# A change to a kernel

A Trainium2 kernel in raw Bass. Each change is traced through the code before it is run; then its result is given, and at the end why.

## The inputs

The reference program's inputs, by name, type and shape:

~~~text
x: float32 [1, 128, 256]
ctx_1024: float32 [1, 12544, 256]
mask_BxS2_ff1: float32 [1, 12544]
mask_BxSxS2_bk0: bool [1, 128, 12544]
L0_xattn_gamma_x: float32 [256]
L0_xattn_beta_x: float32 [256]
L0_xattn_gamma_l: float32 [256]
L0_xattn_beta_l: float32 [256]
L0_xattn_Wq: float32 [256, 512]
L0_xattn_Wkv: float32 [256, 1024]
L0_xattn_Wo: float32 [512, 256]
L0_attn_W_in: float32 [1024, 256]
L0_attn_conv_w: float32 [512, 1, 4]
L0_attn_conv_b: float32 [512]
L0_attn_A_log: float32 [512, 16]
L0_attn_D: float32 [512]
L0_attn_W_out: float32 [256, 512]
L0_ffn_shared_w1: float32 [256, 1024]
L0_ffn_shared_b1: float32 [1024]
L0_ffn_shared_w2: float32 [1024, 256]
L0_ffn_shared_b2: float32 [256]
L0_ffn_router_w: float32 [256, 8]
L0_ffn_router_b: float32 [8]
L0_ffn_exp_w1: float32 [8, 256, 1024]
L0_ffn_exp_b1: float32 [8, 1024]
L0_ffn_exp_w2: float32 [8, 1024, 256]
L0_ffn_exp_b2: float32 [8, 256]
L1_xattn_wq: float32 [256, 256]
L1_xattn_bq: float32 [256]
L1_xattn_wk: float32 [256, 256]
L1_xattn_bk: float32 [256]
L1_xattn_wv: float32 [256, 256]
L1_xattn_bv: float32 [256]
L1_attn_time_mix_k: float32 [1, 1, 256]
L1_attn_time_mix_v: float32 [1, 1, 256]
L1_attn_time_mix_r: float32 [1, 1, 256]
L1_attn_time_mix_g: float32 [1, 1, 256]
L1_attn_time_decay: float32 [16]
L1_attn_time_faaaa: float32 [16]
L1_attn_W_r: float32 [256, 256]
L1_attn_W_k: float32 [256, 256]
L1_attn_W_v: float32 [256, 256]
L1_attn_W_g: float32 [256, 256]
L1_attn_W_o: float32 [256, 256]
L1_attn_ln_w: float32 [256]
L1_attn_ln_b: float32 [256]
L1_ffn_W1: float32 [8, 256, 1024]
L1_ffn_b1: float32 [8, 1024]
L1_ffn_W2: float32 [8, 1024, 256]
L1_ffn_b2: float32 [8, 256]
L1_ffn_Wr: float32 [256, 8]
L1_ffn_br: float32 [8]
L2_xattn_ln_g: float32 [256]
L2_xattn_ln_b: float32 [256]
L2_xattn_w_in: float32 [1024, 256]
L2_xattn_wp_w1: float32 [128, 256]
L2_xattn_wp_b1: float32 [128]
L2_xattn_wp_ln_g: float32 [128]
L2_xattn_wp_ln_b: float32 [128]
L2_xattn_wp_w2: float32 [3, 128]
L2_xattn_wp_b2: float32 [3]
L2_xattn_w_out: float32 [256, 1024]
L2_xattn_b_out: float32 [256]
L2_attn_W_in: float32 [256, 1024]
L2_attn_W_conv: float32 [512, 1, 4]
L2_attn_b_conv: float32 [512]
L2_attn_W_xproj: float32 [512, 48]
L2_attn_W_dt: float32 [16, 512]
L2_attn_b_dt: float32 [512]
L2_attn_A_log: float32 [512, 16]
L2_attn_D: float32 [512]
L2_attn_W_out: float32 [512, 256]
L2_ffn_w1: float32 [256, 128]
L2_ffn_b1: float32 [128]
L2_ffn_w2: float32 [128, 8]
L2_ffn_b2: float32 [8]
L2_ffn_expert_W: float32 [8, 256, 256]
L2_ffn_expert_b: float32 [8, 256]
L3_attn_Wq: float32 [256, 256]
L3_attn_bq: float32 [256]
L3_attn_Wk: float32 [256, 256]
L3_attn_bk: float32 [256]
L3_attn_Wv: float32 [256, 256]
L3_attn_bv: float32 [256]
L3_ffn_W1: float32 [8, 256, 1024]
L3_ffn_b1: float32 [8, 1024]
L3_ffn_W2: float32 [8, 1024, 256]
L3_ffn_b2: float32 [8, 256]
~~~

## The kernel

This version passes the check below. Parts that the changes do not touch are left out, as marked.

~~~python
from contextlib import ExitStack
import numpy as np
import concourse.bass as bass
from concourse import mybir
P = 128
DIM = 256
DC = DIM // P
BANK = 512
EPS = 1e-5
ALU = mybir.AluOpType
ACT = mybir.ActivationFunctionType
AX = mybir.AxisListType
# ... lines 13 to 16 left out
TILES = 7
CHUNK = TILES * P
# ... lines 19 to 29 left out
class Stage:
# ... lines 31 to 36 left out
    def sb(self, name, shape, dt=F32):
        return self.memory.enter_context(self.nc.sbuf_tensor(f"{self.name}_{name}", shape, dt))
    def psum(self, name, banks=1):
        shape = [P, BANK] if banks == 1 else [P, banks, BANK]
        return self.memory.enter_context(self.nc.psum_tensor(f"{self.name}_{name}", shape, F32))
# ... lines 42 to 49 left out
    def __exit__(self, *e):
        if e[0] is None:
            engines = (self.nc.sync, self.nc.gpsimd, self.nc.scalar, self.nc.vector)
            for n, numbers in enumerate(runs_of(s.num for s in self.sems.values())):
# ... lines 54 to 59 left out
    S.unstarted = []
def after(eng, sem, n):
    eng.wait_ge(sem, n + 1)
# ... lines 63 to 83 left out
def norm_vector(dve, link, S, tag, x, xn, w, rows=P):
# ... lines 85 to 92 left out
def norm_scalar(act, S, tag, w, rows=P):
    act.wait_ge(S.sem(tag + "_var"), 1)
    act.activation(w[:rows, 9:10], w[:rows, 8:9], ACT.Sqrt).then_inc(S.sem(tag + "_std"), 1)
def turn_tensor(pe, S, tag, xn, ps, ident, ready=None):
# ... lines 97 to 127 left out
        self.S, self.pairs, self.depth = Stage(nc, name + "w"), pairs, depth
# ... lines 129 to 134 left out
        S, k = self.S, e % self.depth
# ... lines 136 to 158 left out
        S, k, last = self.S, e % self.depth, None
# ... lines 160 to 168 left out
        S, last = self.S, None
# ... lines 170 to 176 left out
        S, k, last = self.S, e % self.depth, None
# ... lines 178 to 187 left out
        self.S = Stage(nc, name)
# ... lines 189 to 200 left out
def l3_attn(nc, A, R):
    H, HD = 16, 16
# ... lines 203 to 210 left out
        pt, pqk, pv = S.psum("pt"), S.psum("pqk"), S.psum("pv")
# ... lines 212 to 254 left out
def l3_ffn(nc, A, R):
    E, FF = 8, 1024
    FC = FF // P
    LIM = 24
    X = R.experts
    with Stage(nc, "l3f") as S:
        b1 = S.sb("b1", [P, E, FC])
# ... lines 262 to 269 left out
        pt, pm = S.psum("pt"), S.psum("pm")
        ph = [S.psum(f"ph{b}", 2) for b in range(2)]
        py = [S.psum(f"py{b}") for b in range(2)]
        with S.nc.Block() as block:
# ... lines 274 to 277 left out
            def _(dve):
# ... lines 279 to 282 left out
                dve.tensor_copy(b1[:, :, :], pm[:, 0:E * FC].rearrange("p (e f) -> p e f", e=E)).then_inc(
# ... lines 284 to 315 left out
            def _(act):
                norm_scalar(act, S, "n", nw)
                act.wait_ge(S.sem("b1_ready"), 1)
                for e in range(E):
                    X.activate(act, e, hT[e % 2], ph[e % 2], ACT.Relu, lambda f: b1[:, e, f:f + 1])
# ... lines 321 to 342 left out
class KeyStats:
# ... lines 344 to 347 left out
    def __init__(self, nc, S, A, R, mem, rows):
        def sb(name, shape, dt=F32):
            return mem.enter_context(nc.sbuf_tensor(f"{S.name}_stats_{name}", shape, dt))
        self.total, self.minus = [sb(n, [P, R.keys // P]) for n in ("total", "minus")]
        self.junk = [sb(f"junk{t}", [P, DIM]) for t in range(self.BY_SCALAR)]
        self.S, self.R, self.M = S, R, R.keys // CHUNK
# ... lines 354 to 398 left out
        at = self.pieces[k]
# ... lines 400 to 414 left out
        at = self.pieces[k]
# ... lines 416 to 418 left out
        at = self.pieces[k]
# ... lines 420 to 422 left out
        at = self.pieces[k]
# ... lines 424 to 431 left out
        at = self.pieces[k]
# ... lines 433 to 437 left out
        self.S = S
# ... lines 439 to 456 left out
def rotated_keys(nc, S, A, R, qb, w_k, bias_k, other, top, chunks, seed, loads):
# ... lines 458 to 464 left out
    with ExitStack() as mem:
        def sb(name, shape, dt=F32):
            return mem.enter_context(nc.sbuf_tensor(f"{S.name}_max_{name}", shape, dt))
        def ps(name, banks=1):
            shape = [P, BANK] if banks == 1 else [P, banks, BANK]
            return mem.enter_context(nc.psum_tensor(f"{S.name}_max_{name}", shape, F32))
# ... lines 471 to 482 left out
        with nc.Block() as block:
# ... lines 484 to 623 left out
            def _(pe):
# ... lines 625 to 642 left out
                def scores(b, i, p):
# ... lines 644 to 655 left out
                def both(ahead, now):
                    block_of_keys(*ahead, 0)
                    scores(*now, 0)
                    other_keys(*ahead, 0)
                    block_of_keys(*ahead, 1)
                    scores(*now, 1)
                    other_keys(*ahead, 1)
                def score_all(b, i):
                    scores(b, i, 0)
                    scores(b, i, 1)
# ... lines 666 to 692 left out
def parts_to_rows(eng, rows, parts, which, sem):
    for n, s in enumerate(which):
# ... lines 695 to 714 left out
        self.S, self.rows, self.qT, self.copies = S, rows, qT, copies
# ... lines 716 to 740 left out
class KeyChunks:
    def __init__(self, nc, S, A, R, mem, heads, kc, kt_src, v_src, project, masks):
        def sb(name, shape, dt=F32):
            return mem.enter_context(nc.sbuf_tensor(f"{S.name}_att_{name}", shape, dt))
        self.S, self.masks, self.wide = S, masks, heads == 8
# ... lines 746 to 768 left out
def attend(nc, S, R, heads, per_chunk, q, chunks, w_v, bias_v, top, masks, O, sums, last_tile=None, side=None):
# ... lines 770 to 777 left out
    with mem:
        def sb(name, shape, dt=F32):
            return mem.enter_context(nc.sbuf_tensor(f"{S.name}_att_{name}", shape, dt))
# ... lines 781 to 784 left out
        pt = [sb(f"pt{b}", [P, 8, P]) for b in range(2)]
# ... lines 786 to 808 left out
        def weighed(i, t, o):
            if wide or o:
                return sem(f"weighed{t % 2}"), i * vuses + t // 2
            return sem("weighed_first"), i * per_body + t
        def weighed_before(i, t, o):
            if wide or o == 0:
                return weighed(i, t, o)
            return sem(f"weighed{(t + 1) % 2}"), i * vuses + (t + 1) // 2
        with nc.Block() as block:
            @block.sync
            def _(sp):
# ... lines 820 to 826 left out
                with sp.Fori(0, steps - 1) as i:
                    for b in range(2):
                        side.load(sp, 2 * i + b + 1)
                        done, n = weighed(i, TILES * (b + 1) - 1, octets - 1)
# ... lines 831 to 843 left out
            def _(dve):
# ... lines 845 to 862 left out
                def subtract(i, t):
                    u, j = octet_counts(i, t, 0)
                    after(dve, sem(f"scores{u}"), j + 1)
                    after(dve, *weighed(i, t, 0))
# ... lines 867 to 875 left out
                def tile(i, t):
# ... lines 877 to 883 left out
                    after(dve, sem(f"weighed{vb}"), j)
# ... lines 885 to 923 left out
            def _(act):
                def exps(i, t, o):
# ... lines 926 to 930 left out
                    after(act, sem(f"scores{u}"), j + 1)
# ... lines 932 to 954 left out
            def _(pe):
# ... lines 956 to 971 left out
                def scores(i, t, o, keys=None):
# ... lines 973 to 999 left out
                    last.then_inc(sem(f"scores{u}"), 1)
                def weigh(i, t, o, vals=None):
                    u, j = octet_counts(i, t, o)
                    vb, jv = tile_counts(i, t)
                    after(pe, sem(f"probs{u}"), j + 1)
                    if vals is None:
                        after(pe, sem(f"v{vb}"), jv + 1)
                    vv = v[vb] if vals is None else vals
                    for k in range(8):
                        h = 8 * o + k
                        if wide:
                            out = O[64 * (h % 2):64 * (h % 2) + vd, (h // 2) * P:(h // 2 + 1) * P]
                            lhs = vv[:, h, :]
                        else:
                            out = O[32 * (h % 4):32 * (h % 4) + vd + 1, (h // 4) * P:(h // 4 + 1) * P]
                            lhs = vv[:, h, :]
                        last = pe.matmul(out, lhs, pt[u][:, h // 2 + 4 * (h % 2) if wide else k, :], start=False, stop=False, skip_group_check=True)
                    done, n = weighed(i, t, o)
                    last.then_inc(done, 1)
# ... lines 1019 to 1028 left out
                def start(i, t, o, last_body):
                    scores(i, t, o)
                    if project and o == 0:
                        if t + 1 < per_body:
                            values(i, t + 1)
                        elif not last_body:
                            values(i + 1, 0)
                def body(i, last_body):
                    for n, (t, o) in enumerate(order):
                        if n + 1 < len(order):
                            start(i, *order[n + 1], last_body)
                        elif not last_body:
                            start(i + 1, *order[0], False)
                        weigh(i, t, o)
                if project:
                    values(0, 0)
                start(0, 0, 0, steps == 1)
                clear()
                if wide:
                    pe.wait_ge(S.sem("tops"), 1)
                if steps > 1:
                    with pe.Fori(0, steps - 1) as i:
                        body(i, False)
                body(steps - 1, True)
                if last_tile:
                    scores(steps, 0, 0, keys=last_tile[0])
                    weigh(steps, 0, 0, vals=last_tile[1])
            @block.gpsimd
            def _(pool):
# ... lines 1058 to 1066 stand in the diff
            return mem.enter_context(nc.sbuf_tensor(f"{S.name}_side_{name}", shape, dt))
        self.S, self.per_chunk = S, 2 if halves else 1
        if spare is None:
            self.xin, self.rest = sb("xin", [P, DC, CHUNK]), sb("rest", [P, DC, CHUNK])
            self.kp = [sb(f"kp{b}", [P, 3, DC, CHUNK], BF16) for b in range(self.per_chunk)]
        else:
            self.xin, self.rest, part = spare.room_for_splitting()
            self.kp = [part]
        self.kf = self.xin
        self.src = (A["ctxT"].rearrange("(c p) k -> c p k", p=P) if src is None else src).rearrange(
            "c p (n k) -> n p c k", k=CHUNK)
        self.dst = R.KS.rearrange("c p (n k) -> n p c k", k=CHUNK)
    def sem(self, n):
        return self.S.counted("side_" + n)
    def load(self, sp, m):
        after(sp, self.sem("rest"), self.per_chunk * m)
        sp.sem_inc(self.S.sem("side_begun"), 1)
        sp.dma_start(self.xin[:, :, :], self.src[bass.ds(m, 1)].squeeze(0)).then_inc(self.sem("xin"), 16)
    def spill(self, sp, i, b):
        m = 2 * i + b
        after(sp, self.sem("low"), self.per_chunk * (m + 1))
        sp.sem_inc(self.S.sem("side_begun"), 1)
        sp.dma_start(self.dst[bass.ds(m, 1)].squeeze(0), self.parts(b).rearrange(
            "p s c k -> p (s c) k")).then_inc(self.sem(f"spilled{b}"), 16)
# ... lines 1091 to 1143 left out
class Heads16:
    def __init__(self, nc, S, A, R, masks):
        self.nc, self.S, self.A, self.R, self.keyed = nc, S, A, R, masks == "key"
        first = R.first
        self.high, self.kt = [first.high], [first.kt]
        if self.keyed:
# ... lines 1150 to 1157 left out
        self.v_src = A["ctxT"].rearrange("(c p) (n k) -> n p c k", p=P, k=CHUNK) if self.keyed else A["ctx"].rearrange(
            "(n t p) d -> n p t d", t=TILES, p=P)
    def allocate(self, mem, q_rows, proj):
        nc, S = self.nc, self.S
        def sb(name, shape, dt=F32):
            return mem.enter_context(nc.sbuf_tensor(f"{S.name}_{name}", shape, dt))
        self.q_rows, self.proj = q_rows, proj
        self.high.append(sb("high1", [P, DC, CHUNK], BF16))
        self.vin.append(sb("vin1", [P, DC, CHUNK] if self.keyed else [P, TILES, DIM]))
        self.kt.append(sb("kt1", [STACK + 3, 16, CHUNK], BF16))
        if self.keyed:
# ... lines 1169 to 1173 left out
        self.ring = [mem.enter_context(nc.psum_tensor(f"{S.name}_ring{u}", [P, BANK], F32)) for u in range(3)]
# ... lines 1175 to 1185 left out
    def load_mask(self, sp, i, b):
        src = self.mask_src[bass.ds(i * 2 + b, 1)].squeeze(0)
        if self.keyed:
# ... lines 1189 to 1197 left out
    def load_first(self, sp):
        self.load_high(sp, 0, 0)
        if self.keyed:
# ... lines 1201 to 1204 left out
    def run(self, lead, q, qb, qb_turned, O, bias):
        nc, S, R, keyed, sem, q_rows = self.nc, self.S, self.R, self.keyed, self.sem, self.q_rows
        H = 16
        C = R.keys // CHUNK
        steps = C // 2
# ... lines 1210 to 1212 left out
        def ahead(i, b, n):
            return i + (b + n) // 2, (b + n) % 2
        def exists(i, b, n):
            return not isinstance(i, int) or 2 * i + b + n < C
        def bodies(eng, body, unrolled=False):
            if unrolled:
                for i in range(steps - 1):
                    body(i, 0)
                    body(i, 1)
            else:
                with eng.Fori(0, steps - 1) as i:
                    body(i, 0)
                    body(i, 1)
            body(steps - 1, 0)
            body(steps - 1, 1)
        def ring_items(more):
            items = []
            for j in range(PAIRS):
                items += [("quad", 2 * j), ("quad", 2 * j + 1)]
                if keyed and j % 2 == 0 and j // 2 + 1 < TILES:
                    items.append(("values", j // 2 + 1))
                elif keyed and j % 2 == 0 and more:
                    items.append(("values", 0))
                if not keyed and j == TOP_PAIR and more:
                    items.append(("top", 0))
                if j == FACTOR_PAIR and more:
                    items.append(("factors", 0))
            return items
        full, short = ring_items(True), ring_items(False)
# ... lines 1242 to 1257 stand in the diff
            topT, parts = sb("topT", [H, P]), sb("top_parts", [H, 3, P], BF16)
# ... lines 1259 to 1265 stand in the diff
            with nc.Block() as block:
                @block.sync
                def _(sp):
                    def top_to_rows(i, b):
                        m = 2 * i + b
                        after(sp, sem("split"), m + 1)
                        if not isinstance(m, int) or m:
                            after(sp, sem(f"rows{1 - b}"), (i + b) * 16)
                        sp.dma_start(rows_dram.rearrange("n h q -> h n q"), parts[:, :, :]).then_inc(
                            sem("rows_out"), 16)
                        after(sp, sem("rows_out"), (m + 1) * 16)
                        sp.dma_start(q_rows[b][STACK:STACK + 3].rearrange("n h q -> n (h q)"),
                                     rows_dram.rearrange("n h q -> n (h q)")).then_inc(sem(f"rows{b}"), 16)
                    lead.sync(sp)
                    self.ones_rows(sp, 1)
                    top_to_rows(0, 0)
                    q.second_copy(sp)
                    lead.last_sync(sp)
                    def body(i, b):
                        m = 2 * i + b
                        i1, b1 = ahead(i, b, 1)
                        i2, b2 = ahead(i, b, 2)
                        if exists(i, b, 2):
                            after(sp, sem("max_read"), units * (m + 1))
                            sp.sem_inc(S.sem("high_begun"), 1)
                            self.load_high(sp, i2, b2)
                            self.load_mask(sp, i2, b2)
                        if exists(i, b, 1):
                            if keyed:
                                after(sp, filled, N * m + full.index(("values", TILES - 1)) + 1)
                            else:
# ... lines 1297 to 1303 stand in the diff
                    bodies(sp, body)
                @block.vector
                def _(dve):
                    lead.vector(dve)
                    dve.wait_ge(S.sem("constants"), 7)
                    def mask_bias(i, b):
                        after(dve, sem(f"mq{b}"), (i + 1) * 16)
                        dve.tensor_scalar(mrow[b][:, :], self.mq[b][:, :], -1.0, MASK_BIG, ALU.add,
                                          ALU.mult).then_inc(sem(f"mrow{b}"), 1)
                    def mask_tiles(i, b):
                        after(dve, sem(f"mrow{b}"), i + 1)
                        dve.tensor_copy(self.mtile[b][:, :], mrow[b][:, :]).then_inc(sem(f"mtile{b}"), 1)
                    def maximum(i, b, x):
                        m = 2 * i + b
                        if x == 0:
                            after(dve, sem(f"mrow{b}"), (i + 1) * 16 if keyed else i + 1)
                            after(dve, sem("max_read"), units * m)
                            if not isinstance(m, int) or m > 1:
                                after(dve, sem("gap"), m - 1)
                        after(dve, sem(f"maxima{x % 2}"), units // 2 * m + x // 2 + 1)
                        dve.sem_inc(S.sem("max_begun"), 1)
                        dve.tensor_tensor_reduce(junk[x % 2][:, :, :], pm[x % 2][:, :, 0:SPLIT],
                                                 mrow[b][:, :].rearrange("p (s k) -> p s k", s=2), 1.0,
                                                 top[1 - b][:, x:x + 1], ALU.add, ALU.max,
                                                 top[b][:, x:x + 1]).then_inc(sem("max_read"), 1)
                    def split_top(i, b, count):
                        m = 2 * i + b
                        k = 0
                        def link(ins):
                            nonlocal k
                            k += 1
                            ins.then_inc(sem("split_link"), 1)
                            after(dve, sem("split_link"), m * 5 + k)
                        after(dve, sem("rows_out"), m * 16)
                        after(dve, taken, count)
                        for n in range(3):
                            link(dve.tensor_copy(parts[:, n, :], topT[:, :]))
                            if n < 2:
                                link(dve.tensor_tensor(topT[:, :], topT[:, :], parts[:, n, :], ALU.subtract))
                        dve.sem_inc(sem("split"), 1)
                    if not keyed:
                        mask_bias(0, 0)
                    for x in range(units):
                        maximum(0, 0, x)
                    split_top(0, 0, N - first + 1)
                    if not keyed:
                        mask_tiles(0, 0)
                        mask_bias(0, 1)
                    for x in range(AHEAD_UNITS):
                        maximum(0, 1, x)
                    dve.wait_ge(S.sem("zeroed"), 1)
# ... lines 1355 to 1380 stand in the diff
                        dve.wait_ge(S.sem("late_loads"), lead.late.total)
                        link(dve.tensor_tensor(R.x[:, :], R.x[:, :], bias[:, :], ALU.add))
                    dve.wait_ge(S.sem("o_turned"), 1)
                    rows = ring[0][:, :].rearrange("p (h f) -> p h f", f=32)
                    link(dve.reciprocal(rec[:, :], rows[:, :, 16]))
                    link(dve.tensor_tensor(out[:, :, :], rows[:, :, 0:16],
                                           rec[:, :].unsqueeze(2).broadcast_to([P, H, 16]), ALU.mult))
                    dve.tensor_tensor(R.x[:, :], R.x[:, :], out[:, :, :].rearrange("p h d -> p (h d)"), ALU.add)
                @block.scalar
                def _(act):
                    lead.scalar(act)
                    q.queue(act)
                    act.sem_inc(taken, N - first + 1)
                    def quad(i, b, n, at):
                        m = 2 * i + b
# ... lines 1396 to 1402 stand in the diff
                                                 bias=R.mask_col[:, bass.ds(m * TILES + n // 4, 1)])
                        else:
                            ins = act.activation(into, scores, ACT.Exp)
                        ins.then_inc(taken, 1)
                    def values(b, t, bank):
                        return act.activation(v[b][:, t, :, 0:16], bank[:, 0:DIM].rearrange("p (h d) -> p h d", h=H),
                                              ACT.Copy)
                    def top_rows(bank):
                        act.activation(topT[:, :], bank[0:H, top_at:top_at + P], ACT.Copy, scale=-1.0).then_inc(
                            taken, 1)
                    after(act, filled, N - first + 1)
                    top_rows(ring[(N - first) % 3])
                    if keyed:
                        after(act, filled, N)
                        values(0, 0, ring[(N - 1) % 3]).then_inc(taken, 1)
                    def body(i, b):
                        m = 2 * i + b
                        i1, b1 = ahead(i, b, 1)
                        for at, (kind, n) in enumerate(full if exists(i, b, 1) else short):
                            if kind == "quad":
                                quad(i, b, n, at)
                            if kind == "quad" and n == 2 * FACTOR_PAIR - 3 and exists(i, b, 1):
                                after(act, sem("gap"), m + 1)
                                act.activation(fac[:, :, :], gap[:, :].unsqueeze(2).broadcast_to([P, H, 32]),
                                               ACT.Exp).then_inc(sem("fac"), 1)
                            if kind != "quad":
                                after(act, filled, N * (m + 1) + at + 1)
                            if kind == "values":
                                copied = values(b if n else b1, n, ring[at % 3])
                            has_top = exists(i, b, 1) and (kind == "top" or (kind == "values" and n == TOP_PAIR // 2 + 1))
                            if has_top:
                                after(act, sem("split"), m + 1)
                                top_rows(ring[at % 3])
                            elif kind == "values":
                                copied.then_inc(taken, 1)
                            if kind == "factors":
                                after(act, sem("rescaled"), m + 1)
                                act.activation(F[:, :], ring[at % 3][:, :], ACT.Copy).then_inc(taken, 1)
                    act.activation(fac[:, 0, 0:1], R.ident[:, 0:1], ACT.Exp)
                    bodies(act, body)
                @block.tensor
# ... lines 1444 to 1450 stand in the diff
                        if t == 0:
                            after(pe, sem(f"vin{b}"), (i + 1) * 16)
                        for d in range(DC):
                            last = pe.matmul(bank[:, 0:DIM], vin[b][:, d, t * P:(t + 1) * P], w_v[:, d, :],
                                             start=(d == 0), stop=(d == DC - 1))
                        return last
                    def max_unit(i, b, x):
                        m = 2 * i + b
                        if x == 0:
                            after(pe, sem(f"high{b}"), (i + 1) * 48)
                        if not isinstance(m, int) or units * m + x > 1:
                            after(pe, sem("max_read"), units * m + x - 1)
                        c, g = x // 8, x % 8 // 2
                        for side, stationary in enumerate((qb, qb_turned)):
                            at = (32 * g + 64 * side) % P
                            last = pe.matmul(pm[x % 2][:, side, 0:SPLIT], stationary[c][at:at + 32, x % 8, :],
                                             high[b][at:at + 32, c, side * SPLIT:(side + 1) * SPLIT], start=True,
                                             stop=True)
                        last.then_inc(sem(f"maxima{x % 2}"), 1)
                    def turn_top(i, b, bank):
                        after(pe, sem("max_read"), units * (2 * i + b + 1))
                        return pe.transpose(bank[0:H, top_at:top_at + P], top[b][:, :], R.ident[:, :])
                    def spread_factors(bank):
                        for g in range(4):
                            last = pe.matmul(bank[:, g * P:(g + 1) * P],
                                             fac[:, 4 * g:4 * g + 4, :].rearrange("p h d -> p (h d)"),
                                             R.ident[:, :], start=True, stop=True)
                        return last
                    def quad(i, b, n, bank):
                        t = n // 4
                        for k in range(4):
                            h = 4 * (n % 4) + k
                            last = pe.matmul(bank[:, k * P:(k + 1) * P], kt[b][:, h, t * P:(t + 1) * P],
                                             q_rows[b][:, h, :], start=(k == 0), stop=(keyed and k == 3),
                                             skip_group_check=True)
                        if not keyed:
                            last = pe.matmul(bank[:, :].rearrange("p (k q) -> p k q", q=P),
                                             self.mtile[b][:, t * P:(t + 1) * P],
                                             R.ident16[:, :].unsqueeze(1).broadcast_to([P, 4, P]), start=False,
                                             stop=True, skip_group_check=True)
                        return last
                    def group(i, b, j):
                        m = 2 * i + b
                        i1, b1 = ahead(i, b, 1)
                        at = place(i, b, ("quad", 2 * j))
                        items = full if exists(i, b, 1) else short
                        if j == 0:
                            after(pe, sem(f"kt{b}"), (i + 1) * 16 * len(PARTS_OF_K))
# ... lines 1499 to 1506 stand in the diff
                            kind, n = items[at]
                            bank = ring[at % 3]
                            after(pe, taken, N * (m + 1) + at - 2)
                            if kind == "values":
                                last = value_unit(i if n else i1, b if n else b1, n, bank)
                            if exists(i, b, 1) and (kind == "top" or (kind == "values" and n == TOP_PAIR // 2 + 1)):
                                last = turn_top(i1, b1, bank)
                            if kind == "factors":
                                after(pe, sem("fac"), m + 1)
                                last = spread_factors(bank)
                            last.then_inc(filled, 1)
                            at += 1
                    def weigh(i, b, j):
                        m = 2 * i + b
                        after(pe, taken, N * (m + 1) + place(i, b, ("quad", 2 * j + 1)) + 1)
                        if j == 0:
                            if not keyed:
                                after(pe, sem(f"v{b}"), i + 1)
                            after(pe, sem("rescaled"), m + 1)
# ... lines 1526 to 1532 stand in the diff
                    for x in range(units):
                        if x == units // 2:
                            pe.wait_ge(S.sem("masked_q"), 2)
                            pe.wait_ge(S.sem("queries_last"), 2)
                        max_unit(0, 0, x)
                    turn_top(0, 0, ring[(N - first) % 3]).then_inc(filled, 1)
                    if keyed:
                        pe.wait_ge(S.sem("late_loads"), lead.late.total)
                        value_unit(0, 0, 0, ring[(N - 1) % 3]).then_inc(filled, 1)
                    for x in range(AHEAD_UNITS // 2):
                        max_unit(0, 1, x)
# ... lines 1544 to 1562 stand in the diff
                        last = pe.transpose(ring[0][:, n * P:(n + 1) * P], o_sb[:, n, :], R.ident[:, :])
                    last.then_inc(S.sem("o_turned"), 1)
                @block.gpsimd
                def _(pool):
                    start_counts(pool, S)
                    pool.memset(zl[:, :], 0.0).then_inc(S.sem("constants"), 1)
                    pool.memset(zr[:, :], 0.0).then_inc(S.sem("constants"), 1)
                    for b in range(2):
                        pool.memset(v[b][:, :, :, 16:17], 1.0).then_inc(S.sem("constants"), 1)
                        pool.memset(top[b][:, :], -3.0e38).then_inc(S.sem("constants"), 1)
                    pool.memset(F[:, :], 1.0).then_inc(S.sem("constants"), 1)
                    lead.gpsimd_first(pool)
                    q.gpsimd(pool)
                    lead.gpsimd(pool)
                    if not keyed:
                        def copy_values(i, b):
                            after(pool, sem(f"vin{b}"), (i + 1) * 16)
                            pool.sem_inc(S.sem("copy_begun"), 1)
                            pool.tensor_copy(v[b][:, :, :, 0:16], vin[b][:, :, :].rearrange(
                                "p t (h d) -> p t h d", h=H)).then_inc(sem(f"v{b}"), 1)
                        copy_values(0, 0)
                        def body(i, b):
                            if exists(i, b, 1):
                                after(pool, weighed, PAIRS * (2 * i + b) + 1)
                                copy_values(*ahead(i, b, 1))
                        bodies(pool, body)
def l3_xattn(nc, A, R):
    H = 16
    R.ahead = AheadWeights(nc, "l3aw", [
        ("w", [P, DC, 3 * DIM], [((slice(None), slice(None), slice(n * DIM, (n + 1) * DIM)), by_rows(A[f"L3_attn_{name}"]))
                                 for n, name in enumerate(("Wq", "Wk", "Wv"))]),
        ("bias", [P, 3 * DIM], [((slice(None), slice(n * DIM, (n + 1) * DIM)), A[f"L3_attn_{name}"].partition_broadcast(P))
                                for n, name in enumerate(("bq", "bk", "bv"))])])
    with R.heads_last.S as S:
        xn, nw = S.sb("xn", [P, DIM]), S.sb("nw", [P, 16])
        qb = [S.sb(f"qb{c}", [P, 8, P], BF16) for c in range(DC)]
        qb_turned = [S.sb(f"qb_turned{c}", [P, 8, P], BF16) for c in range(DC)]
        hm = S.sb("hm", [P, 8])
        R.ident16 = S.sb("ident16", [P, P], BF16)
        qT = S.sb("qT", [P, DC * P])
        q_rows = [S.sb(f"q_rows{b}", [STACK + 3, 16, P], BF16) for b in range(2)]
        O = S.psum("O")
        with ExitStack() as keep:
            heads = R.heads_last
            heads.allocate(keep, q_rows, None)
            q = QueryRows(nc, S, keep, q_rows, qT, 1)
            pt = heads.ring[0]
            class Lead:
                def sync(self, sp):
                    sp.dma_start(hm[:, :], A["c_head16"]).then_inc(S.sem("hm"), 16)
# ... lines 1613 to 1658 left out
def l1_xattn(nc, A, R):
    H = 16
    R.folded = FoldedKeys(nc, A, R.first.vin)
    R.early = DecayWeights(nc, A)
    with R.heads.S as S:
# ... lines 1664 to 1676 left out
        pt, pq, _ = heads.ring
        loads = Loads(S.sem("loads"))
        class Lead:
            def __init__(self):
                self.late = Loads(S.sem("late_loads"))
            def sync(self, sp):
# ... lines 1683 to 1688 left out
                self.late(sp.dma_start(w[:, 1, :, :], by_rows(A["L1_xattn_wv"])))
                self.late(sp.dma_start(bv[:, :], A["L1_xattn_bv"].partition_broadcast(P)))
# ... lines 1691 to 1722 left out
def l0_xattn(nc, A, R):
    H, HD, KC = 8, 64, 4
    INNER = H * HD
    R.ahead = AheadWeights(nc, "l0aw", [("w_in", [P, DC, 1024], [(slice(None), by_rows(A["L0_attn_W_in"]))])])
    with Stage(nc, "l0x") as S:
# ... lines 1728 to 1737 left out
        with ExitStack() as mem:
            def sb(name, shape, dt=F32):
                return mem.enter_context(nc.sbuf_tensor(f"l0x_{name}", shape, dt))
# ... lines 1741 to 1913 left out
        with ExitStack() as mem:
            def sb(name, shape, dt=F32):
                return mem.enter_context(nc.sbuf_tensor(f"l0x_{name}", shape, dt))
            ones = sb("ones", [P, P])
            rec = sb("rec", [P, KC, P])
# ... lines 1919 to 1922 left out
            with nc.Block() as block:
# ... lines 1924 to 1928 left out
                def _(dve):
# ... lines 1930 to 1932 left out
                    link(dve.reciprocal(rec[:, :, :], pr[:, :].rearrange("p (s q) -> p s q", s=KC)))
                    dve.tensor_tensor(oT[:, :, :], O[:, :].rearrange("p (s q) -> p s q", s=KC), rec[:, :, :],
# ... lines 1935 to 1957 left out
def l2_xattn(nc, A, R):
    H, HD = 8, 128
    W = H * HD
# ... lines 1961 to 1965 left out
    with Stage(nc, "l2x") as S:
# ... lines 1967 to 1972 left out
        b1, lg, lb = S.sb("b1", [H, HD]), S.sb("lg", [H, HD]), S.sb("lb", [H, HD])
# ... lines 1974 to 1981 left out
        small, late = Loads(S.sem("small_loads")), Loads(S.sem("late_loads"))
        with ExitStack() as mem:
            def sb(name, shape, dt=F32):
                return mem.enter_context(nc.sbuf_tensor(f"l2x_{name}", shape, dt))
# ... lines 1986 to 2024 left out
            with nc.Block() as block:
                @block.sync
                def _(sp):
# ... lines 2028 to 2043 left out
                    small(sp.dma_start(b1[:, :], A["L2_xattn_wp_b1"].partition_broadcast(H)))
# ... lines 2045 to 2058 left out
                    late(sp.dma_start(wo, by_rows(A["L2_xattn_w_out"])))
# ... lines 2060 to 2068 left out
                def _(dve):
# ... lines 2070 to 2154 left out
                    link(dve.tensor_tensor(h1[:, :], h1_out, b1[:, :], ALU.add))
# ... lines 2156 to 2234 left out
                def _(pe):
# ... lines 2236 to 2319 left out
                    pe.wait_ge(S.sem("late_loads"), late.total)
# ... lines 2321 to 2418 left out
        pt, pi, pg, po = S.psum("pt"), S.psum("pi"), S.psum("pg"), S.psum("po")
        pd, py = S.psum("pd"), S.psum("py")
# ... lines 2421 to 2578 left out
    R.ahead = AheadWeights(nc, "l2aw", [("w_in", [P, DC, 1024], [(slice(None), by_rows(A["L2_attn_W_in"]))])])
# ... lines 2580 to 2582 left out
class DecayWeights:
    def __init__(self, nc, A):
        self.S, self.A, self.H = Stage(nc, "l1a"), A, 16
        S = self.S
# ... lines 2587 to 2599 left out
    def load_weights(self, sp):
        A, loads = self.A, self.loads
        for n, name in enumerate(("r", "k", "v", "g")):
# ... lines 2603 to 2610 left out
        S = self.S
# ... lines 2612 to 2618 left out
        S = self.S
# ... lines 2620 to 2622 left out
        S, H = self.S, self.H
# ... lines 2624 to 2634 left out
def l1_attn(nc, A, R):
    H, HD = 16, 16
    E = R.early
    S = E.S
    with ExitStack() as banks:
        def psum(name, count=1):
            shape = [P, BANK] if count == 1 else [P, count, BANK]
            return banks.enter_context(nc.psum_tensor(f"l1a_{name}", shape, F32))
# ... lines 2643 to 2651 left out
        pt, prk, pvg, po = psum("pt"), psum("prk"), psum("pvg"), psum("po")
# ... lines 2653 to 2770 left out
def l0_ffn(nc, A, R):
    E, FF = 8, 1024
    FC = FF // P
    X = R.experts
    with Stage(nc, "l0f") as S:
        b1 = S.sb("b1", [P, E + 1, FC])
# ... lines 2777 to 2783 left out
        pt, pm = S.psum("pt"), S.psum("pm")
        ph = [S.psum(f"ph{b}", 2) for b in range(2)]
        py = [S.psum(f"py{b}") for b in range(2)]
        with S.nc.Block() as block:
# ... lines 2788 to 2792 left out
            def _(dve):
# ... lines 2794 to 2798 left out
                dve.tensor_copy(b1[:, :, :], pm[:, 0:(E + 1) * FC].rearrange("p (e f) -> p e f", f=FC)).then_inc(
# ... lines 2800 to 2828 left out
            def _(act):
# ... lines 2830 to 2832 left out
                for e in range(E + 1):
                    X.activate(act, e, hT[e % 2], ph[e % 2], ACT.Gelu, lambda f: b1[:, (e + E) % (E + 1), f:f + 1])
# ... lines 2835 to 2859 left out
class FoldedKeys:
    W = 1024
    def __init__(self, nc, A, room):
        self.S, self.A = Stage(nc, "l2w"), A
        self.mean = room[:, 0:self.W]
        S = self.S
# ... lines 2866 to 2878 left out
        S = self.S
# ... lines 2880 to 2885 left out
        S = self.S
# ... lines 2887 to 2895 left out
        S = self.S
# ... lines 2897 to 2904 left out
        S = self.S
# ... lines 2906 to 2914 left out
def l1_ffn(nc, A, R):
    E, FF = 8, 1024
    FC = FF // P
    F, X = R.folded, R.experts
    with Stage(nc, "l1f") as S:
        b1 = S.sb("b1", [P, E, FC])
# ... lines 2921 to 2927 left out
        pt, pb = S.psum("pt"), S.psum("pb", 2)
        ph = [S.psum(f"ph{b}", 2) for b in range(2)]
        py = S.psum("py")
        with S.nc.Block() as block:
            @block.sync
            def _(sp):
                X.rest(sp)
                F.load_first(sp, A["ctxT"].rearrange("(c p) (n k) -> n p c k", p=P, k=CHUNK)[0])
            @block.vector
            def _(dve):
# ... lines 2938 to 2942 left out
                dve.tensor_copy(b1[:, :, :], pb[:, 0, 0:E * FC].rearrange("p (e f) -> p e f", f=FC)).then_inc(
# ... lines 2944 to 2967 left out
            def _(act):
# ... lines 2969 to 2971 left out
                for e in range(E):
                    if e >= 2:
                        act.wait_ge(X.S.sem("y"), e - 1)
                    for f in range(FC):
                        if f % 4 == 0:
                            act.wait_ge(S.sem("masked"), 2 * e + 1 + f // 4)
                        last = act.activation(hT[e % 2][:, f, :], masked[e % 2][:, f // 4, (f % 4) * P:(f % 4 + 1) * P],
                                              ACT.Relu, bias=b1[:, e, f:f + 1])
# ... lines 2980 to 3005 left out
            def _(pool):
                F.fold(pool)
    X.S.__exit__(None, None, None)
    R.early.S.__exit__(None, None, None)
class RoutedWeights:
    E, HID = 8, 128
    def __init__(self, nc, A):
        self.S, self.A = Stage(nc, "l2f"), A
        S, E = self.S, self.E
        self.w1, self.b1 = S.sb("w1", [P, DC, self.HID]), S.sb("b1", [P, 1])
# ... lines 3016 to 3018 left out
    def load(self, sp):
        A, loads = self.A, self.loads
        loads(sp.dma_start(self.w1[:, :, :], by_rows(A["L2_ffn_w1"])))
        loads(sp.dma_start(self.b1[:, :], column(A["L2_ffn_b1"]), allow_slow_non_contiguous=True))
# ... lines 3023 to 3027 left out
def l2_ffn(nc, A, R):
    W = R.routed
    E = W.E
    w1, b1, w2, b2, we, be = W.w1, W.b1, W.w2, W.b2, W.we, W.be
    with W.S as S:
# ... lines 3033 to 3036 left out
        pt, ph, pl, pb = [S.psum(n) for n in ("pt", "ph", "pl", "pb")]
        py = S.psum("py", E // 2)
        with S.nc.Block() as block:
# ... lines 3040 to 3043 left out
            def _(dve):
# ... lines 3045 to 3049 left out
                dve.tensor_scalar(hT[:, :], ph[:, 0:P], b1[:, 0:1], 0.0, ALU.add, ALU.max).then_inc(S.sem("hT"), 1)
# ... lines 3051 to 3136 left out
def program(nc, A, x_name, y_name, layers):
# ... lines 3138 to 3140 left out
    with ExitStack() as memory:
        def sb(name, shape, dt=F32):
            return memory.enter_context(nc.sbuf_tensor(name, shape, dt))
# ... lines 3144 to 3202 left out
~~~

## The check

Each version is built for the chip and then run in the instruction-level simulator with its race detector on. The run must end, and the outputs must be finite and agree with the reference within bounds. A version can fail by a data race, a semaphore race, a deadlock, NaN or inf, wrong values, a read of memory that it has not written, or a refusal by the build. The simulator fills memory that was never written with NaN and refuses most reads of bytes that still belong to an earlier tile.

## Change 1, to the kernel above

~~~diff
--- before.py
+++ after.py
@@ -1058,9 +1058,11 @@
                 start_counts(pool, S)
 SPLIT = CHUNK // 2
 PAIRS = 2 * TILES
-AHEAD_UNITS = 10
-LATE_STEPS, EARLY_STEPS = (0, 0, 2, 2, 3, 3), (5, 5, 7, 7, 9, 9, 10, 10, 12, 12)
-GAP_STEP, TOP_PAIR, SPLIT_STEP, FACTOR_PAIR = 4, 6, 7, 9
+AHEAD_UNITS = 11
+LATE_TILES, EARLY_TILES = ((0, 0), (0, 0), (0, 1), (1, 0), (1, 0)), (
+    (2, 0), (2, 0), (3, 0), (3, 0), (4, 0), (4, 0), (5, 0), (5, 0), (6, 0), (6, 0), (6, 1))
+GAP_TILE, TOP_PAIR, SPLIT_TILE, FACTOR_PAIR = 2, 8, 3, 9
+PROBS = 8
 class SplitKeys:
     def __init__(self, nc, S, A, R, mem, src=None, halves=False, spare=None):
         def sb(name, shape, dt=F32):
@@ -1242,16 +1244,18 @@
         N = len(full)
         first = 2 if keyed else 1
         taken, filled, weighed = [S.sem(f"fl_{n}") for n in ("taken", "filled", "weighed")]
+        begun = PROBS // 2
         def place(i, b, item):
             return (full if exists(i, b, 1) else short).index(item)
-        def unit_list(i, b, j):
-            found = [(*ahead(i, b, 1), AHEAD_UNITS + n) for n, at in enumerate(LATE_STEPS) if at == j and exists(i, b, 1)]
-            return found + [(*ahead(i, b, 2), n) for n, at in enumerate(EARLY_STEPS) if at == j and exists(i, b, 2)]
+        def unit_list(i, b, t, late):
+            slot = (t, late)
+            found = [(*ahead(i, b, 1), AHEAD_UNITS + n) for n, at in enumerate(LATE_TILES) if at == slot and exists(i, b, 1)]
+            return found + [(*ahead(i, b, 2), n) for n, at in enumerate(EARLY_TILES) if at == slot and exists(i, b, 2)]
         with mem:
             def sb(name, shape, dt=F32):
                 return mem.enter_context(nc.sbuf_tensor(f"{S.name}_{name}", shape, dt))
             v = [sb(f"v{b}", [P, TILES, H, 17]) for b in range(2)]
-            pt = [sb(f"prob{u}", [P, 4, P]) for u in range(4)]
+            pt = [sb(f"prob{u}", [P, 4, P]) for u in range(PROBS)]
             junk = [sb(f"junk{n}", [P, 2, SPLIT], BF16) for n in range(2)]
             top = [sb(f"top{b}", [P, H]) for b in range(2)]
             gap, fac, F = sb("gap", [P, H]), sb("fac", [P, H, 32]), sb("F", [P, BANK])
@@ -1259,7 +1263,8 @@
             zl, zr = sb("zl", [P, P], BF16), sb("zr", [P, BANK], BF16)
             ring, pm = self.ring, self.pm
             rows_dram = nc.dram_tensor(f"{S.name}_top_rows", (3, H, P), BF16, kind="Internal").ap()
-            o_sb, rec, out = sb("o", [P, 4, P]), sb("rec", [P, H]), sb("out", [P, H, 16])
+            o_sb = F[:, :].rearrange("p (s q) -> p s q", s=4)
+            rec, out = sb("rec", [P, H]), sb("out", [P, H, 16])
             top_at = DIM if keyed else 0
             if keyed:
                 w_v = self.proj
@@ -1297,7 +1302,7 @@
                                 after(sp, sem(f"v{b1}"), i1)
                             sp.sem_inc(S.sem("values_begun"), 1)
                             self.load_values(sp, i1, b1)
-                            after(sp, weighed, PAIRS * m + 2)
+                            after(sp, weighed, PAIRS * m + begun)
                             sp.sem_inc(S.sem("stack_begun"), 1)
                             self.load_stack(sp, i1, b1)
                             top_to_rows(i1, b1)
@@ -1355,26 +1360,26 @@
                     def body(i, b):
                         m = 2 * i + b
                         i1, b1 = ahead(i, b, 1)
-                        after(dve, weighed, PAIRS * m + 1)
+                        after(dve, weighed, PAIRS * m + begun - 1)
                         after(dve, taken, N * m + full.index(("factors", 0)) + 1)
                         dve.tensor_tensor(O[:, :], O[:, :], F[:, :], ALU.mult).then_inc(sem("rescaled"), 1)
                         if not keyed and exists(i, b, 1):
                             mask_tiles(i1, b1)
-                        for j in range(PAIRS):
-                            if j == GAP_STEP and exists(i, b, 1):
+                        for t in range(TILES):
+                            if t == GAP_TILE and exists(i, b, 1):
                                 after(dve, sem("max_read"), units * (m + 2))
                                 dve.tensor_tensor(gap[:, :], top[b][:, :], top[b1][:, :], ALU.subtract).then_inc(
                                     sem("gap"), 1)
-                            if j == GAP_STEP and not keyed and exists(i, b, 2):
+                            if t == GAP_TILE and not keyed and exists(i, b, 2):
                                 mask_bias(*ahead(i, b, 2))
-                            for unit in unit_list(i, b, j):
+                            for unit in unit_list(i, b, t, 0) + unit_list(i, b, t, 1):
                                 maximum(*unit)
-                            if j == SPLIT_STEP and exists(i, b, 1):
+                            if t == SPLIT_TILE and exists(i, b, 1):
                                 at = full.index(("values", TOP_PAIR // 2 + 1) if keyed else ("top", 0))
                                 split_top(i1, b1, N * (m + 1) + at + 1)
                     bodies(dve, body)
                     link = Link(dve, S.sem("finish_link"))
-                    after(dve, weighed, PAIRS * C + 1)
+                    after(dve, weighed, PAIRS * C + begun - 1)
                     dve.tensor_copy(o_sb[:, :, :], O[:, :].rearrange("p (s q) -> p s q", s=4)).then_inc(
                         S.sem("o_copied"), 1)
                     if bias is not None:
@@ -1396,7 +1401,7 @@
                         if n % 2 == 0:
                             after(act, weighed, PAIRS * m + n // 2)
                         after(act, filled, N * (m + 1) + at + 1)
-                        into, scores = pt[n % 4][:, :, :], ring[at % 3][:, :].rearrange("p (k q) -> p k q", q=P)
+                        into, scores = pt[(TILES * 4 * b + n) % PROBS][:, :, :], ring[at % 3][:, :].rearrange("p (k q) -> p k q", q=P)
                         if keyed:
                             act.sem_inc(S.sem("exps_begun"), 1)
                             ins = act.activation(into, scores, ACT.Exp,
@@ -1444,7 +1449,7 @@
                 def _(pe):
                     lead.tensor(pe)
                     pe.sem_inc(filled, N - first + 1)
-                    pe.sem_inc(weighed, 2)
+                    pe.sem_inc(weighed, begun)
                     pe.wait_ge(S.sem("constants"), 7)
                     pe.matmul(O[:, :], zl[:, :], zr[:, :], start=True, stop=True).then_inc(S.sem("zeroed"), 1)
                     def value_unit(i, b, t, bank):
@@ -1499,8 +1504,8 @@
                             after(pe, sem(f"rows{b}"), (i + 1) * 16)
                             if not keyed:
                                 after(pe, sem(f"mtile{b}"), i + 1)
-                        after(pe, taken, N * (m + 1) + at - 1)
                         for n in (2 * j, 2 * j + 1):
+                            after(pe, taken, N * (m + 1) + at + n - 2 * j - 2)
                             quad(i, b, n, ring[(at + n - 2 * j) % 3]).then_inc(filled, 1)
                         at += 2
                         while at < len(items) and items[at][0] != "quad":
@@ -1526,7 +1531,7 @@
                         for n in (2 * j, 2 * j + 1):
                             for k in range(4):
                                 last = pe.matmul(O[32 * k:32 * k + 17, n % 4 * P:(n % 4 + 1) * P],
-                                                 v[b][:, n // 4, 4 * (n % 4) + k, :], pt[n % 4][:, k, :], start=False,
+                                                 v[b][:, n // 4, 4 * (n % 4) + k, :], pt[(TILES * 4 * b + n) % PROBS][:, k, :], start=False,
                                                  stop=False, skip_group_check=True)
                         last.then_inc(weighed, 1)
                     pe.wait_ge(S.sem("queries"), 2)
@@ -1544,19 +1549,24 @@
                     q.wait(pe)
                     pe.wait_ge(S.sem("ones_rows"), 32)
                     group(0, 0, 0)
+                    group(0, 0, 1)
                     for x in range(AHEAD_UNITS // 2, AHEAD_UNITS):
                         max_unit(0, 1, x)
                     q.wait_second(pe)
                     def body(i, b):
                         i1, b1 = ahead(i, b, 1)
-                        for j in range(PAIRS):
-                            if j + 1 < PAIRS:
-                                group(i, b, j + 1)
-                            elif exists(i, b, 1):
-                                group(i1, b1, 0)
-                            for unit in unit_list(i, b, j):
+                        for t in range(TILES):
+                            for j in (2 * t + 2, 2 * t + 3):
+                                if j < PAIRS:
+                                    group(i, b, j)
+                                elif exists(i, b, 1):
+                                    group(i1, b1, j - PAIRS)
+                            for unit in unit_list(i, b, t, 0):
                                 max_unit(*unit)
-                            weigh(i, b, j)
+                            for j in (2 * t, 2 * t + 1):
+                                weigh(i, b, j)
+                            for unit in unit_list(i, b, t, 1):
+                                max_unit(*unit)
                     bodies(pe, body, unrolled=True)
                     pe.wait_ge(S.sem("o_copied"), 1)
                     for n in range(4):
~~~

### Trace

1. The diff, hunk by hunk.
 - Constants: `AHEAD_UNITS` 10→11; late and early maxima units now sit at (tile, late) slots; `GAP_TILE` 2, `TOP_PAIR` 8, `SPLIT_TILE` 3; `PROBS = 8`.
 - Setup: `begun = PROBS // 2` = 4; `unit_list` takes a tile and a late flag; `pt` grows from 4 to 8 SBUF buffers.
 - `o_sb` becomes a view of `F`.
 - Sync: the wait before `load_stack` becomes `PAIRS * m + begun`.
 - Vector: the rescale and final waits use `begun - 1`; the loop runs by tile.
 - Scalar: the probability index becomes `(TILES * 4 * b + n) % PROBS`.
 - Tensor: `pe.sem_inc(weighed, begun)`; the ring wait is per quad; `weigh` uses the new index; two groups of lead; groups, units and weighs run by tile.
 - GpSimd: no hunk.

2. Probability slots. A chunk has 28 quads. For b=1 the offset is 28, and 28 % 8 = 4, so quad 0 of chunk 1 takes slot 4, right after slot 3 of quad 27. Two chunks make 56, and 56 % 8 = 0. The slot is the global quad number mod 8. Scalar waits `after(act, weighed, PAIRS * m + n // 2)`, a value of G+1 for global pair G. With a start of 4 that needs G-3 weighs, that is pairs 0..G-4. Pair G reuses the slots of pair G-4, so this closes. First trips: G=3 needs value 4, present at once; G=4 needs one weigh.

3. Ring of three. Does the split wait free the bank? For the item at `at`, Tensor now waits `N * (m + 1) + at - 2` plus one. In the non-keyed form N = 28+1+1 = 30 and `taken` starts at 30. at=0 needs 29, at=1 needs 30, at=2 needs 31, which is the top-row copy out of `ring[2]`. at=3 needs 32, which is quad 0 taken from `ring[0]`. In the keyed form N = 28+7+1 = 36, the start is 35, and both at=1 and the first values unit follow the same pattern. The non-quad items already used `at - 2`. This closes.

4. Can the two-pair lead deadlock? At t=0 of chunk m, Tensor issues groups 2 and 3, units 11 and 12 of chunk m+1, then weighs 0 and 1. Group 3's quads need earlier items taken; Scalar's exp for pair 2 needs value 14m+3, so 14m-1 weighs, all issued. Weigh 0 needs `rescaled`; Vector's rescale needs value 14m+4, so 14m weighs, also issued, and the factor copy of the chunk before. Unit 11 needs unit 9 read and unit 12 needs unit 10, both early units of the previous body. Unit 13 at (0,1) needs unit 11, which Vector reads after the rescale. No cycle there.

5. Gap, top and factors. Late units end at (1,0), so gap at t=2 has its 16 maxima. Scalar's factor exp comes after quad 15, in pair 7. Tensor issues pair 7 at t=2, and groups 8 and 9 at t=3; group 9 carries the factors item and needs `fac`, which needs `gap`, which is reached in Vector's t=2. In keyed form the top rides on values 5 after pair 8, and `TOP_PAIR // 2 + 1` = 5. Split at t=3 waits for that item taken. Early unit counts are 11 and late 5, together 16. The orders of maxima on Tensor and Vector agree: slot (t,0), then (t,1).

6. `o_sb` in `F`. F's last reader is the last rescale on Vector. The final copy waits for every weigh, and each chunk's weighs wait for `rescaled`; the last Scalar write of F is awaited by `taken` before that rescale. The view is [P, 4, P] fp32, a full match for 512 columns. The transposes wait on `o_copied`. This closes.

7. Waits on `weighed` under the new start of 4, with done = value - 4. The old start was 2.
 - Sync: `PAIRS * m + begun` needs 14m+5, done 14m+1; formerly 14m+3 - 2 = 14m+1. Same guarantee.
 - Rescale: 14m+4, done 14m; formerly 14m+2 - 2 = 14m. Same.
 - Final: value 14C+4, all weighs done. Same.
 - GpSimd: `after(pool, weighed, PAIRS * (2 * i + b) + 1)` is unchanged. It needs 14m+2. Formerly done 14m; now done is only 14m-2.

8. What does that wait protect? The copy that follows is `pool.tensor_copy(v[b][:, :, :, 0:16], vin[b]...)` for chunk m+1, with b1 = 1-b. This is the buffer of chunk m-1. For m=0 it fills `v[1]`, never used, so nothing is harmed. For m=1 it fills `v[0]` for chunk 2. The value needed is 16, so 12 weighs done: pairs 0..11 of chunk 0. Pairs 12 and 13 still read `v[b][:, n // 4, ...]` with n = 24..27, which is `v[0][:, 6, ...]`. The copy covers all seven tiles, tile 6 included.

9. Might another wait order them? The copy's other wait is `vin{b}`, the load. In Sync's body m the shown gates on that load are maxima reads of chunks up to m, which finish in the first tiles of chunk m-1, and `after(sp, sem(f"v{b1}"), i1)`, the earlier copy. The preceding body's `top_to_rows` needs `split`, done around t=3 of chunk m-1. The stack load with its 14m+5 wait comes after `load_values` in body m. None of these requires weighs 12 and 13 of chunk m-1. Lines 1297 onward appear in the diff context, and the `v` wait is there. The TensorE reads and the GpSimd write are on separate engines, which the Trainium skill's architecture overview says run in parallel and synchronise only through semaphores.

10. Is this branch used? `l3_xattn` calls `heads.allocate(keep, q_rows, None)` with no projection, while the keyed form reads `w_v = self.proj`. So that stage takes the non-keyed branch, and `for m` ≥ 1 occurs with more than two chunks. On values, tile 6 could be overwritten with chunk 2's values before the weighs finish, but the unordered pair is there whatever the timing.

11. Remaining places. `mask_tiles` writes `mtile[b1]` after the rescale, so after all groups of chunk m-1. `mask_bias` for chunk m+2 precedes the early units at t=2. `load_stack` waits for weigh 0 of chunk m, behind all of chunk m-1's groups. SBUF grows by 8 KiB for `pt` less 2 KiB for `o_sb`; the total cannot be formed from the printed lines.

12. Weighing. The counter's start was raised by 2 and every consumer was adjusted except GpSimd's copy into `v`. From m=1 on, the copy may run against the last two weighs of the previous chunk. Space is the only other risk and is unconfirmed. The forecast is a data race on `v` between GpSimd's write and TensorE's reads.

Verdict before the run: it fails with a data race (chance of passing: 4 in 100).

### Result

The version failed with a data race.

~~~text
RaceCondition: Single-core race (core 0)
WRITE(l3x_v0) without proper synchronization with prior op READ(l3x_v0) which is PE instruction #9536, but this WRITE is only synchronized with PE instructions through #9511.
Prior Instruction I-14423 :  PE Matmult wait:S[l3x_fl_taken]>=59 out=[dt.float32@l3x_O_set:[[512, 17], [1, 128]]] in=[dt.float32@l3x_prob0_set:[[512, 128], [1, 128]], dt.float32@l3x_v0_set+1632:[[1904, 128], [1, 17]]] start_tensor_calc=False stop_tensor_calc=False tile_size=(128, 32) tile_position=(0, 0) 
Current Instruction I-19057 :  PL TensorCopy out=[dt.float32@l3x_v0_set:[[1904, 128], [17, 112], [1, 16]]] in=[dt.float32@first_vin_set:[[1792, 128], [1, 1792]]]  update:S[l3x_fl_v0]++1
~~~

## Trying a fix

Steps 7 and 8 found it. The READ at `l3x_v0_set+1632` is tile 6 (6 * 272), and its `l3x_fl_taken` wait of 59 = 30 + 27 + 2 marks pair 12 of chunk 0. The WRITE is GpSimd's copy for chunk 2, whose unchanged wait counts only pairs 0 to 11.

~~~diff
--- before.py
+++ after.py
@@ -1594,5 +1594,5 @@
                         def body(i, b):
                             if exists(i, b, 1):
-                                after(pool, weighed, PAIRS * (2 * i + b) + 1)
+                                after(pool, weighed, PAIRS * (2 * i + b) + begun - 1)
                                 copy_values(*ahead(i, b, 1))
                         bodies(pool, body)
~~~

The wait becomes 14m+4, so all 14m weighs of earlier chunks precede the copy, as before the change. At m=0 it needs 4, which Tensor's opening increment supplies. For later m those weighs need only values already copied, so no cycle arises. The other printed waits on `weighed` already match the new start. What remains is a hidden fault in the keyed stage or in left-out lines; the patch adds no space. A pass is likely. Chance of passing: 87 in 100.

The patched version passed the check.

The run confirms that with `begun - 1` the check reports no race, deadlock or wrong value; the patched version was not run on a chip. The patch cures the fault. It restores the old guarantee of 14m completed weighs and gives up neither the eight probability buffers nor the two-pair lead. The printed lines show no other wait on `weighed` that needs mending.

## Why change 1 failed

The deciding rule is that a write into a reused buffer must be ordered after every earlier read of the bytes it replaces. Under the old start, `PAIRS * (2 * i + b) + 1` stood for 14m completed weighs, up to the last of chunk m-1, and that protected `v`. The Trainium skill's architecture overview calls unsynchronised access to the same memory a real hazard, so a chip is exposed too (not run).

The trace in hindsight. Steps 7 and 8 decided it, and step 9 rightly found no other ordering. Step 12 is false where it says "every consumer was adjusted except GpSimd's copy into `v`". Scalar's `after(act, weighed, PAIRS * m + n // 2)` is also unchanged; it is sound because the probability buffers went from 4 to 8, as step 2 computed. Step 10 inferred the non-keyed branch, since the construction of `heads_last` is left out; the message's copy from `first_vin` confirms it. The patched version keeps the larger buffers and the two-pair lead, so its pass settles the doubt over space (step 11) and bears out step 4, which found no cycle, for the build and simulator.

To carry over. When a change alters a semaphore's starting value, recompute for each waiter, on every engine, how many real completions its wait now guarantees, including waiters in code the diff leaves untouched, and compare that with the last access that the wait must cover.
